# A change to a kernel

A Trainium2 kernel in raw Bass. Each change is traced through the code before it is run; then its result is given, and at the end why.

## The inputs

The reference program's inputs, by name, type and shape:

~~~text
L0_attn_x: float32 [2, 2048, 256]
L0_attn_Wqkv_w: float32 [768, 256]
L0_attn_Wqkv_b: float32 [768]
L0_attn_proj: float32 [24, 16]
L0_attn_out_w: float32 [256, 256]
L0_attn_out_b: float32 [256]
L0_ffn_cn_w1: float32 [256, 256]
L0_ffn_cn_b1: float32 [256]
L0_ffn_cn_w2: float32 [256, 128]
L0_ffn_cn_b2: float32 [128]
L0_ffn_cn_w3: float32 [128, 64]
L0_ffn_cn_b3: float32 [64]
L0_ffn_cn_w4: float32 [64, 1]
L0_ffn_cn_b4: float32 [1]
L0_ffn_gc_w1: float32 [256, 128]
L0_ffn_gc_b1: float32 [128]
L0_ffn_gc_w2: float32 [128, 64]
L0_ffn_gc_b2: float32 [64]
L0_ffn_gc_w3: float32 [64, 1]
L0_ffn_gc_b3: float32 [1]
L0_ffn_adaptive_range: float32 [1]
~~~

## The kernel

This version passes the check below. Parts that the changes do not touch are left out, as marked.

~~~python
from contextlib import ExitStack
from math import sqrt
import concourse.bass as bass
from concourse import mybir
ds = bass.ds
ALU = mybir.AluOpType
ACT = mybir.ActivationFunctionType
F32 = mybir.dt.float32
F16 = mybir.dt.float16
BF16 = mybir.dt.bfloat16
AX_X = mybir.AxisListType.X
P = 128
# ... lines 13 to 15 left out
D1, D2, D3 = 256, 128, 64
# ... lines 17 to 21 left out
HEADS, DH, FEAT = 16, 16, 24
STAGE_COLS = 4 * 512 + 8 * FEAT + 128 + 6
KEPT_COLS = 512 + 256 + 256
def macaron_kernel(nc, x_in, attn_rows, attn_kept_in, ffn_packed, out):
    BATCH, SEQ, DM = x_in.shape
    NBLK = BATCH * SEQ // P
    BLK_B = SEQ // P
    HALVES = DM // P
    TILE = 512
    TILES_B = SEQ // TILE
    BLK_T = TILE // P
    CYCLES = 3
    MCH = D1 // P
    assert HALVES == 2 and DM == 256 and D2 == P and D3 == 64 and SEQ % TILE == 0
    x_blocks = x_in.rearrange("b (n p) c -> p (b n) c", p=P)
    out_blocks = out.rearrange("b (n p) c -> p (b n) c", p=P)
    with ExitStack() as keep:
        def sb(name, shape, dt, scope=keep):
            return scope.enter_context(nc.sbuf_tensor(name, shape, dt))
        def psum(name, shape, scope, dt=F32):
            return scope.enter_context(nc.psum_tensor(name, shape, dt))
# ... lines 43 to 49 stand in the diff
        eps_col = sb("eps_col", [P, 1], F32)
        stats = sb("stats", [P, NBLK, 6], F32)
        packed = sb("packed", [P, PACKED_COLS], F32)
        def part(name):
            at, width = PACKED[name]
            return packed[:, at:at + width]
        w1 = part("w1").rearrange("p (k n) -> p k n", k=HALVES)
        w2 = part("w2").rearrange("p (k n) -> p k n", k=MCH)
# ... lines 58 to 66 left out
        x_loaded = [sem(f"x_loaded{i}", keep) for i in range(STEPS)]
        loaded = sem("loaded", keep)
        constants = sem("constants", keep)
# ... lines 70 to 75 left out
        def make_constants(pool):
            nc.gpsimd.memset(ident[:, :], 0.0).then_inc(constants, 1)
            nc.gpsimd.memset(twist_sign[:, :], 1.0).then_inc(constants, 1)
# ... lines 79 to 86 left out
        def ffn_weights(mark):
            mark(nc.vector.tensor_scalar(w1[:, 1, :], w1[:, 1, :], twist_sign[:, 0:1], None, ALU.mult))
            nc.vector.tensor_scalar(g1[:, 1, :], g1[:, 1, :], twist_sign[:, 0:1], None, ALU.mult)
            nc.vector.tensor_copy(w4_rep[:, :], w4.broadcast_to([P, P]))
            nc.vector.tensor_copy(g3_rep[:, :], g3.broadcast_to([D3, P]))
            nc.vector.tensor_scalar(b4_half[:, :], b4_half[:, :], 0.5, None, ALU.mult)
# ... lines 93 to 100 stand in the diff
            TILES = BATCH * TILES_B
            assert CYCLES == 3 and TILES_B == 4 and BATCH == 2 and MCH == HALVES == 2
            HALF = TILE // 2
# ... lines 104 to 106 left out
            assert sorted(order) == [(t, c) for t in range(TILES) for c in range(CYCLES)]
            units_at = {-1: [(0, 0), (1, 0)], 0: [(0, 1), (2, 0)], 1: [(1, 1), (3, 0)], 2: [(2, 1)], 3: [(3, 1)],
                        8: [(4, 0)], 9: [(4, 1)], 10: [(5, 0)], 11: [(5, 1)], 12: [(6, 0)], 13: [(6, 1)],
# ... lines 110 to 115 stand in the diff
            finished_at = {}
            for t in range(TILES_B):
                n = order.index((t, CYCLES - 1)) + 4
# ... lines 119 to 139 left out
            def slot(tile):
                return tile % TILES_B
            def source(blk):
                return x_tok[:, blk + (1 if first else 0), :]
# ... lines 144 to 150 stand in the diff
                c_times = sb(name + "_c_times", [P, MCH, TILE], F32, scope)
                act1 = sb(name + "_act1", [P, MCH, TILE], F32, scope)
                act2 = sb(name + "_act2", [P, TILE], F32, scope)
                act3 = sb(name + "_act3", [P, HALF], F32, scope)
                gate = sb(name + "_gate", [P, 2, TILE], F32, scope)
# ... lines 156 to 160 left out
                GAINS = TILES_B if last else 2
# ... lines 162 to 172 left out
                std = start["std"] if start else sb(name + "_std", [P, NBLK], F32, scope)
                rstd = start["rstd"] if start else sb(name + "_rstd", [P, NBLK], F32, scope)
                ps1 = psum(name + "_ps1", [P, MCH, TILE], scope)
                ps2 = psum(name + "_ps2", [P, TILE], scope)
                ps3 = psum(name + "_ps3", [P, TILE], scope)
                ps4 = psum(name + "_ps4", [P, 2, TILE], scope)
                ps_turn = psum(name + "_ps_turn", [P, 2, 2, DM], scope)
# ... lines 180 to 186 stand in the diff
                mean_parts = sem(name + "_mean_parts", scope)
                g_prod = sem(name + "_g_prod", scope)
                g_act = sem(name + "_g_act", scope)
                base_parts = sem(name + "_base_parts", scope)
                unit_done = sem(name + "_unit_done", scope)
                unit_kept = sem(name + "_unit_kept", scope)
                l2_done = sem(name + "_l2_done", scope)
                l3_done = sem(name + "_l3_done", scope)
                l4_done = sem(name + "_l4_done", scope)
                gelu1_done = sem(name + "_gelu1_done", scope)
                gelu2_done = sem(name + "_gelu2_done", scope)
                gelu3_done = sem(name + "_gelu3_done", scope)
                gate_done = sem(name + "_gate_done", scope)
                tok_done = sem(name + "_tok_done", scope)
                c_done = sem(name + "_c_done", scope)
                inner = sem(name + "_inner", scope)
                y_done = sem(name + "_y_done", scope)
                gains_done = sem(name + "_gains_done", scope)
                shift_done = sem(name + "_shift_done", scope)
                final_done = sem(name + "_final_done", scope)
                stored = [sem(f"{name}_stored{i}", scope) for i in range(2)] if last else None
                if first:
                    stage.update(yz=yz, y_next=y_next, ps1=ps1, ps2=ps2, ps3=ps3, ps4=ps4, ps_turn=ps_turn,
# ... lines 210 to 217 stand in the diff
                    return row.unsqueeze(1).broadcast_to([P, MCH, TILE])
                def quarters(rows):
                    return rows.rearrange("p (q c) -> p q c", q=4)
                with nc.Block() as block:
                    @block.tensor
                    def _(pe):
                        def fill(times, bank):
                            for _ in range(times):
                                nc.tensor.matmul(bank[:, 0:HALF], w1[:, 0, 0:P], w1[:, 0, :], start=True, stop=True)
                        def turn_normed(tile):
                            if tile >= STARTED:
# ... lines 229 to 235 stand in the diff
                                                                xn_tok(tile)[:, 2 * pair + j, h * P:(h + 1) * P],
                                                                ident[:, :])
                                m.then_inc(xn_turned, 1)
                        def global_layer(b, layer):
                            at = slice(b, b + 1)
                            bank = ps4[:, 1, HALF + 8:HALF + 9] if b == 0 else ps_turn[:, 0, 0, 0:1]
# ... lines 242 to 249 left out
                                                      stop=True) if layer == 1 else
                                     nc.tensor.matmul(bank, g3_rep[:, :], gact2[:, at], start=True,
                                                      stop=True))
# ... lines 253 to 267 stand in the diff
                            if j == 0:
                                pe.wait_ge(g_act, 3)
                            else:
# ... lines 271 to 290 left out
                        def second_layer(j):
                            for k in range(MCH):
                                pe.wait_ge(gelu1_done, MCH * j + k + 1)
                                if k == 0 and j > 0:
                                    pe.wait_ge(gelu2_done, j)
                                nc.tensor.matmul(ps2[:, :], w2[:, k, :], act1[:, k, :], start=(k == 0),
                                                 stop=(k == MCH - 1)).then_inc(l2_done, 1)
# ... lines 298 to 300 left out
                        if not start:
                            pe.wait_ge(w_ready, 1)
# ... lines 303 to 333 left out
                        if first:
                            stage["tensor"](pe)
                    @block.scalar
                    def _(act):
                        def keep_normed(tile):
                            for pair in range(2):
                                act.wait_ge(xn_turned, tile * 2 + pair + 1)
# ... lines 341 to 347 stand in the diff
                            at = slice(b, b + 1)
                            bank = ps4[:, 1, HALF + 8:HALF + 9] if b == 0 else ps_turn[:, 0, 0, 0:1]
                            act.wait_ge(g_prod, 3 * b + layer + 1)
# ... lines 351 to 357 left out
                        def deviations(part):
                            low, high = parts[part]
                            act.wait_ge(stats_done, 2 * high if first else high - (BLK_B if start else 0))
                            nc.scalar.activation(std[:, low:high], moments[:, low:high, 1], ACT.Sqrt,
                                                 bias=eps_col[:, 0:1]).then_inc(std_done, 1)
                        def keep_unit(tile, which):
                            u = unit_order.index((tile, which))
                            if tile >= TILES_B:
# ... lines 366 to 372 stand in the diff
                            if c == 0:
                                act.wait_ge(unit_kept, kept_count(tile, 0))
                            else:
                                act.wait_ge(y_done, y_count(tile, c - 1))
                            if n > 0:
                                act.wait_ge(l2_done, MCH * (n - 1) + m_ch + 1)
                            src = yz[:, slot(tile), 0, m_ch, :] if c == 0 else y_next[:, slot(tile), m_ch, :]
                            nc.scalar.activation(act1[:, m_ch, :], src, ACT.Gelu,
                                                 bias=b1[:, m_ch:m_ch + 1]).then_inc(gelu1_done, 1)
                        def gates(j):
                            tile, c = order[j]
                            act.wait_ge(l4_done, j + 1)
                            if c < CYCLES - 1:
# ... lines 386 to 388 left out
                                nc.scalar.activation(gate[:, i % 2, :].rearrange("p (h q) -> p h q", h=2), ps4[:, :, 0:HALF],
                                                     ACT.Tanh, bias=b4_half[:, 0:1], scale=0.5).then_inc(gate_done, 1)
                            nc.scalar.activation(t_tok[:, tile, c, :].rearrange("p (h i) -> p h i", h=2), ps4[:, :, HALF:HALF + 2],
                                                 ACT.Tanh, bias=b4_half[:, 0:1], scale=0.5).then_inc(tok_done, 1)
                        def shift(tile, blocks=range(BLK_T)):
# ... lines 394 to 396 left out
                            for i in blocks:
                                old, new = quarters(source(tile * BLK_T + i)), quarters(shifted[:, tile % SHIFTS, i, :])
                                for at, bias in ((slice(0, None, 3), 3), (slice(1, 3), 4)):
                                    nc.scalar.activation(new[:, at, :], old[:, at, :], ACT.Identity,
                                                         bias=gains[:, tile % GAINS, bias, i:i + 1],
                                                         scale=gains[:, tile % GAINS, 0, i:i + 1]).then_inc(shift_done, 1)
# ... lines 403 to 417 left out
                        for n in range(JOBS + 4):
# ... lines 419 to 436 left out
                            if 1 <= n < JOBS + 1:
                                j = n - 1
                                act.wait_ge(l2_done, MCH * (j + 1))
# ... lines 440 to 460 left out
                    if first:
                        @block.gpsimd
                        def _(pool):
                            make_constants(pool)
                            pool.wait_ge(xn_ready, TILES_B)
# ... lines 466 to 468 left out
                    def _(dve):
                        marks = [0]
                        def mark(ins):
                            marks[0] += 1
                            ins.then_inc(inner, 1)
                            return marks[0]
                        def statistics_of(low, high):
                            if first:
                                for blk in range(low, high):
                                    if blk % BLK_T == 0:
                                        dve.wait_ge(x_loaded[blk // BLK_T], 16)
                                    nc.vector.bn_stats(stats[:, blk, :], source(blk)).then_inc(stats_done, 1)
                                dve.wait_ge(stats_done, low + high)
                            for blk in range(low, high):
                                nc.vector.bn_aggr(moments[:, blk, :], stats[:, blk, :]).then_inc(stats_done, 1)
                        def deviations(part):
                            low, high = parts[part]
                            dve.wait_ge(std_done, part + (0 if start else 1))
                            nc.vector.reciprocal(rstd[:, low:high], std[:, low:high]).then_inc(rstd_done, 1)
                        def normalise(tile):
# ... lines 489 to 492 left out
                            for i in range(BLK_T):
                                blk = tile * BLK_T + i
# ... lines 495 to 502 stand in the diff
                                "p h (n two) -> p h n two", two=2)[:, :, :, 0]
                            nc.vector.tensor_reduce(mean[:, :, b:b + 1], sums, AX_X, ALU.add).then_inc(mean_parts, 1)
# ... lines 505 to 515 left out
                        def rotate(j):
# ... lines 517 to 520 left out
                            if marks[0]:
                                dve.wait_ge(inner, marks[0])
# ... lines 523 to 529 left out
                            dve.wait_ge(inner, moved)
                            if c == 0:
                                if tile in (2, 3):
                                    dve.wait_ge(xn_turned, 2 * TILES)
                                if tile >= TILES_B:
                                    dve.wait_ge(gelu1_done, MCH * (order.index((tile - TILES_B, 2)) + 1))
# ... lines 536 to 538 left out
                                dve.wait_ge(inner, moved)
                                mark(nc.vector.tensor_tensor(z, z, c_times[:, :, :], ALU.subtract))
                            else:
                                dve.wait_ge(gelu1_done, MCH * (order.index((tile, 1)) + 1))
                                nc.vector.tensor_tensor(new, new, c_times[:, :, :], ALU.add).then_inc(y_done, 1)
                        def first_couplings(j):
# ... lines 545 to 550 left out
                            if marks[0]:
                                dve.wait_ge(inner, marks[0])
# ... lines 553 to 555 left out
                            dve.wait_ge(inner, both)
                            product = mark(tt(kept, c_tok[:, 0, :], c_tok[:, 1, :], ALU.mult))
                            mark(tt(total, c_tok[:, 0, :], c_tok[:, 1, :], ALU.add))
                            dve.wait_ge(inner, product)
                            shares = mark(ts(kept, kept, -1.0, 1.0, ALU.mult, ALU.add))
                            dve.wait_ge(inner, shares)
                            scaled = mark(tt(out[:, 0:2, :], pair_tok[:, :, :],
                                             turn_tok[:, 0:1, :].broadcast_to([P, 2, BLK_T]), ALU.mult))
                            dve.wait_ge(inner, scaled)
                            moved = mark(tt(pair_tok[:, :, :], out[:, 0:2, :],
                                            moments[:, blks, 0:1].rearrange("p b a -> p a b").broadcast_to([P, 2, BLK_T]), ALU.mult))
                            dve.wait_ge(inner, moved)
                            mark(tt(out[:, 2, :], total, kept, ALU.subtract))
                            mark(tt(out[:, 3, :], total, kept, ALU.add))
                        def last_coupling(j):
# ... lines 571 to 575 left out
                            dve.wait_ge(inner, marks[0])
                            c3 = mark(ts(c_tok[:, 2, :], t_tok[:, tile, 2, :], gain[:, 0:1], base[:, b:b + 1], ALU.mult, ALU.add))
                            dve.wait_ge(inner, c3)
# ... lines 579 to 581 left out
                            dve.wait_ge(inner, third)
# ... lines 583 to 585 left out
                            dve.wait_ge(inner, beta_done)
                            ts(minus_beta, beta, -1.0, None, ALU.mult).then_inc(gains_done, 1)
                        def finish(tile, blocks=range(BLK_T)):
                            if last and tile >= 2:
                                dve.wait_ge(stored[tile % 2], 16 * (tile // 2))
                            for i in blocks:
                                blk = tile * BLK_T + i
                                dve.wait_ge(shift_done, 2 * blk + 2)
# ... lines 594 to 596 left out
                                for k, (at, other, factor) in enumerate(pieces if blk % 2 == 0 else pieces[::-1]):
                                    if 2 * blk + k > 1:
                                        dve.wait_ge(final_done, 2 * blk + k - 1)
# ... lines 600 to 602 left out
                        if first:
                            statistics_of(*parts[0])
                            statistics_of(*parts[1])
                            deviations(0)
                            normalise(0)
                            dve.wait_ge(loaded, 16)
# ... lines 609 to 631 stand in the diff
                        for n in range(2, JOBS + 4):
                            for tile in norm_at.get(n, []):
# ... lines 634 to 641 stand in the diff
                                    stage["aggregate"](dve, TILES_B - 1)
                                    stage["features_low"](dve)
                                first_couplings(order.index((tile, 1)))
                            if first and n == JOBS:
# ... lines 646 to 683 left out
                    if last:
                        @block.sync
                        def _(sp):
                            for k in range(TILES):
                                parts_of_tile = [range(0, BLK_T)] if k < TILES - 1 else [range(0, 2), range(2, BLK_T)]
                                for blocks in parts_of_tile:
                                    low, high = blocks[0], blocks[-1] + 1
                                    sp.wait_ge(final_done, 2 * (k * BLK_T + high))
                                    sp.dma_start(out_blocks[:, k * BLK_T + low:k * BLK_T + high, :],
                                                 finals[:, k % 2, low:high, :]).then_inc(stored[k % 2], 16)
                            sp.wait_ge(stored[0], 16 * TILES // 2)
                            sp.wait_ge(stored[1], 16 * (TILES // 2 + 1))
        STRIP = 32
# ... lines 697 to 700 left out
        X_SCALE = sqrt(SCALE)
        FSCALE = 4096.0
        UNSCALE = 1.0 / (FSCALE * FSCALE)
        WSCALE = 64.0
        LOCAL_SHARE = 1.0 - SCALE
        assert DH == 16 and FEAT == 24 and GROUPS == 4 and PER_G == 4
        def first_ffn_and_attention():
            with ExitStack() as scope:
                w_v = [sb(f"w_v_{part}", [P, HALVES, DM], F16, scope) for part in ("high", "low")]
                w_qf = [sb(f"w_qf_{part}", [P, HALVES, HEADS * FEAT], F16, scope) for part in ("high", "low")]
                attn_kept = sb("attn_kept", [P, KEPT_COLS], F32, scope)
# ... lines 712 to 719 stand in the diff
                log_k = nc.dram_tensor("log_k", (NBLK // BLK_T, P, GROUPS, TILE), F32, kind="Internal").ap()
                neg_kmax = sb("neg_kmax", [P, NBLK, GROUPS], F32, scope)
                g_base = sb("g_base", [P, NBLK, HEADS], F32, scope)
# ... lines 723 to 729 left out
                def projections(outer):
# ... lines 731 to 743 left out
                    w_q = [sb(f"w_q_{part}", [P, HALVES, DM], F16, outer) for part in ("high", "low")]
                    w_k = [sb(f"w_k_{part}", [P, HALVES, DM], F16, outer) for part in ("high", "low")]
# ... lines 746 to 765 left out
                    def S(name):
                        return sem("s_" + name, outer)
# ... lines 768 to 862 left out
                    def low_parts(pool):
                        for n in range(STAGES):
                            for ready, high, source, part in ((k_low_ready, k_high_ready, k32(n), 1), (q_low_ready, q_high_ready, q32(), 3)):
                                pool.wait_ge(high, n + 1)
                                if n >= 2:
                                    pool.wait_ge(split_stored[n % 2], 16 * 12 * (n // 2))
                                nc.gpsimd.tensor_tensor(split[:, n % 2, part, :, :], source, split[:, n % 2, part - 1, :, :],
                                                        ALU.subtract).then_inc(ready, 1)
# ... lines 871 to 877 left out
                                m = nc.tensor.matmul(stage["ps1"][:, k, i * HALF_HEADS * FEAT:(i + 1) * HALF_HEADS * FEAT],
                                                     wq_rows[:, i, k * P:(k + 1) * P], flat_proj, start=True, stop=True)
# ... lines 880 to 884 left out
                            m = nc.tensor.matmul(stage["ps1"][:, 0, i * HALF_HEADS * FEAT:(i + 1) * HALF_HEADS * FEAT],
                                                 bq_rep[:, i, :], flat_proj, start=True, stop=True)
                        m.then_inc(feat_product, 1)
                    def weights_high(act, i):
                        act.wait_ge(loaded, 32)
                        nc.scalar.activation((w_q, w_k, w_v)[i][0][:, :, :], wT[i], ACT.Copy, scale=SCALES[i]).then_inc(high_kept, 1)
                    def features_high(act):
                        for k in range(HALVES):
                            act.wait_ge(feat_product, k + 1)
                            nc.scalar.activation(w_qf[0][:, k, :], stage["ps1"][:, k, 0:HEADS * FEAT], ACT.Copy,
                                                 scale=X_SCALE * WSCALE).then_inc(high_kept, 1)
# ... lines 896 to 912 left out
                    def weights_low(dve, i):
                        pair = (w_q, w_k, w_v)[i]
                        dve.wait_ge(high_kept, i + 1)
                        nc.vector.scalar_tensor_tensor(pair[1][:, :, :], wT[i], SCALES[i], pair[0][:, :, :], ALU.mult, ALU.subtract)
                    def features_low(dve):
                        for k in range(HALVES):
                            dve.wait_ge(high_kept, 3 + k + 1)
                            low = nc.vector.scalar_tensor_tensor(w_qf[1][:, k, :], stage["ps1"][:, k, 0:HEADS * FEAT],
# ... lines 921 to 924 left out
                        nc.vector.tensor_scalar(b_qf[:, :], stage["ps1"][:, 0, 0:HEADS * FEAT], X_SCALE, None, ALU.mult)\
# ... lines 926 to 933 left out
                                    m = nc.tensor.transpose(stage["ps_turn"][:, pair, j, h * P:(h + 1) * P],
                                                            xn_tok(n)[:, 2 * pair + j, h * P:(h + 1) * P], ident[:, :])
# ... lines 936 to 958 left out
                                nc.tensor.matmul(stage["ps_turn"][:, 0, :, :].rearrange("p j c -> p (j c)"), w_k[0][:, 0, 0:P],
                                                 x_high[:, 0, 0:TILE], start=True, stop=True)
# ... lines 961 to 997 left out
                        nc.tensor.matmul(stage["ps1"][:, 0, 0:BATCH * HEADS], ones_sq[:, :],
                                         one_row[:, :, :, :].rearrange("p b g r -> p (b g r)"), start=True,
                                         stop=True).then_inc(spread, 1)
                        fill(11)
                    def deviations(act, part):
                        low, high = std_parts[part]
# ... lines 1004 to 1015 left out
                    def on_scalar(act, shift):
# ... lines 1017 to 1024 left out
                        def high(n, which):
# ... lines 1026 to 1050 left out
                    def aggregate(dve, tile):
                        for blk in range(tile * BLK_T, (tile + 1) * BLK_T):
                            nc.vector.bn_stats(stats[:, blk, :], x_tok[:, blk, :]).then_inc(stats_done, 1)
                        dve.wait_ge(stats_done, (tile + 1) * BLK_T)
                        for blk in range(tile * BLK_T, (tile + 1) * BLK_T):
                            nc.vector.bn_aggr(moments[:, blk, :], stats[:, blk, :]).then_inc(aggregated, 1)
                    def reciprocals(dve, part):
                        low, high = std_parts[part]
                        dve.wait_ge(std_done, part + 1)
                        nc.vector.reciprocal(rstd[:, low:high], std[:, low:high]).then_inc(rstd_done, 1)
                        dve.wait_ge(rstd_done, part + 1)
                    def normalise(dve, n):
# ... lines 1063 to 1066 left out
                        for j in range(BLK_T):
                            blk = n * BLK_T + j
# ... lines 1069 to 1071 left out
                    def x_lows(dve, n):
                        for pair in range(2):
                            dve.wait_ge(x_high_ready, 2 * n + pair + 1)
                            at = (n * BLK_T + 2 * pair) * P
                            nc.vector.tensor_tensor(x_low[:, :, at:at + 2 * P].rearrange("p h (j c) -> p h j c", j=2),
                                                    stage["ps_turn"][:, pair, :, :].rearrange("p j (h c) -> p h j c", h=HALVES),
                                                    x_high[:, :, at:at + 2 * P].rearrange("p h (j c) -> p h j c", j=2),
                                                    ALU.subtract).then_inc(x_low_ready, 1)
# ... lines 1080 to 1152 left out
                def attention_blocks(outer, start):
# ... lines 1154 to 1177 left out
                    with ExitStack() as scope:
                        q_parts = [sb(f"q_{part}", [P, 3, GROUPS, P], F16, scope) for part in ("high", "low")]
# ... lines 1180 to 1193 left out
                        qf_parts = [sb(f"qf_{part}", [P, 2, GROUPS, P], F16, scope) for part in ("high", "low")]
# ... lines 1195 to 1201 left out
                        state = sb("kv_state", [P, GROUPS, STRIP], F32, scope)
# ... lines 1203 to 1212 left out
                        pairs = [psum(f"pair{i}", [P, 2, 512], scope) for i in range(3)]
                        ps_local = psum("ps_local", [P, GROUPS * P], scope)
                        ps_global = psum("ps_global", [P, GROUPS * P], scope)
                        Q_PAIR, K_PAIR, F_PAIR = (0, 0, 2, 2), (1, 1, 0, 0), (2, 2, 1, 1)
                        SUM_PAIR, VALUE_PAIR, OUT_PAIR, TURN_PAIR, MAX_PAIR = 0, 2, 0, 1, 2
                        PASSES = ((0, x_high), (1, x_high), (0, x_low))
# ... lines 1219 to 1226 stand in the diff
                        qf_exp_ready, qf_pad_ready = S("qf_exp_ready"), S("qf_pad_ready")
                        log_loaded = S("log_loaded")
                        kf_exp_ready, kf32_ready, kf_high_ready, kf_low_ready = S("kf_exp_ready"), S("kf32_ready"), S("kf_high_ready"), S("kf_low_ready")
                        turned, qf32_ready, kf_tok_ready = S("turned"), S("qf32_ready"), S("kf_tok_ready")
                        qf_high_ready, qf_low_ready = S("qf_high_ready"), S("qf_low_ready")
                        qs_product, qs_max = S("qs_product"), S("qs_max")
                        lift_arg_ready, lift_exp_ready = S("lift_arg_ready"), S("lift_exp_ready")
# ... lines 1234 to 1240 left out
                        r_ready, ctx_parts, ctx_ready = S("r_ready"), S("ctx_parts"), S("ctx_ready")
# ... lines 1242 to 1248 left out
                        def row_of(n):
                            return x_tok[:, n:n + 1, :].rearrange("p a c -> p (a c)")
                        with nc.Block() as block:
                            @block.gpsimd
                            def _(pool):
                                def low_key_features(n):
# ... lines 1255 to 1258 left out
                                    nc.gpsimd.tensor_tensor(kf_low[:, n % RING, :, :], kf32[:, :, :],
                                                            kf_high[:, n % RING, :, :], ALU.subtract).then_inc(kf_low_ready, 1)
                                def shift_features(n):
                                    pool.wait_ge(qf_max_ready, n + 1)
                                    nc.gpsimd.tensor_tensor(qf_tok[:, :, :], qf_tok[:, :, :],
                                                            qf_max[:, :].unsqueeze(2).broadcast_to([P, HEADS, FEAT]),
                                                            ALU.subtract).then_inc(qf_shifted, 1)
                                def low_features(n):
                                    pool.wait_ge(qf_high_ready, n + 1)
                                    wait(pool, f_product, GROUPS * (n - 1))
                                    nc.gpsimd.tensor_tensor(qf_low[:, n % 2, :, :], qf32[:, n % 2, :, :],
                                                            qf_high[:, n % 2, :, :], ALU.subtract).then_inc(qf_low_ready, 1)
                                def output_bias(n):
                                    nc.gpsimd.tensor_tensor(row_of(n), row_of(n), b_o[:, :], ALU.add).then_inc(x_biased, 1)
# ... lines 1273 to 1284 left out
                            def _(sp):
# ... lines 1286 to 1309 left out
                                sp.wait_ge(log_loaded, 16 * NBLK)
# ... lines 1311 to 1594 left out
                            def _(act):
# ... lines 1596 to 1620 left out
                                def turned_features(n):
# ... lines 1622 to 1628 left out
                                    nc.scalar.activation(kf_tok[:, n % 3, :], dst[:, 1, :], ACT.Copy).then_inc(kf_tok_ready, 1)
# ... lines 1630 to 1650 left out
                                def place_maxima(n):
                                    act.wait_ge(max_turned, n + 1)
                                    wait(act, max_placed, 16 * n)
                                    nc.scalar.activation(max_rows[:, :], pairs[MAX_PAIR][:, 1, :].bitcast(BF16)[0:HEADS, 0:P],
                                                         ACT.Copy).then_inc(max_rows_ready, 1)
# ... lines 1656 to 1660 left out
                                def keep_sums(n):
                                    act.wait_ge(local_done, 2 * (n + 1))
                                    wait(act, sums_turned, n)
                                    nc.scalar.activation(sums[:, 0, :], ps_local[:, :], ACT.Copy).then_inc(local_kept, 1)
                                    act.wait_ge(global_done, 2 * (n + 1))
                                    nc.scalar.activation(sums[:, 1, :], ps_global[:, :], ACT.Copy).then_inc(global_kept, 1)
# ... lines 1667 to 1693 left out
                                act.wait_ge(next_counted, 1)
                                nc.scalar.activation(start["std"][:, 0:BLK_B], start["moments"][:, 0:BLK_B, 1], ACT.Sqrt,
                                                     bias=eps_col[:, 0:1]).then_inc(next_std, 1)
                                context_turned(LAST, TURN_PAIR)
                            @block.vector
                            def _(dve):
# ... lines 1700 to 1773 left out
                                def normalise(n, pair):
# ... lines 1775 to 1801 left out
                                    nc.vector.tensor_tensor(ctx[:, :], flat(ctx_a[:, :, :]), ctx[:, :], ALU.add)\
                                        .then_inc(ctx_ready, 1)
                                def add_output(n, pair):
                                    dve.wait_ge(y_product, n + 1)
                                    dve.wait_ge(x_biased, n + 1)
# ... lines 1807 to 1817 stand in the diff
                                    dve.wait_ge(next_rstd, 1)
                                    for tile in range(2):
                                        rows = start["y_next"][:, 2 + tile, :, :].rearrange("p m (i c) -> p (m i) c", c=DM)
                                        for i in range(BLK_T):
                                            blk = tile * BLK_T + i
                                            nc.vector.tensor_scalar(rows[:, i, :], x_tok[:, blk, :], start["moments"][:, blk, 0:1],
# ... lines 1824 to 1830 stand in the diff
                                    if now:
                                        maximum(s, 0)
                                        values(s)
# ... lines 1834 to 1923 left out
~~~

## The check

Each version is built for the chip and then run in the instruction-level simulator with its race detector on. The run must end, and the outputs must be finite and agree with the reference within bounds. A version can fail by a data race, a semaphore race, a deadlock, NaN or inf, wrong values, a read of memory that it has not written, or a refusal by the build. The simulator fills memory that was never written with NaN and refuses most reads of bytes that still belong to an earlier tile.

## Change 1, to the kernel above

~~~diff
--- before.py
+++ after.py
@@ -43,7 +43,10 @@
         def sem(name, scope):
             return scope.enter_context(nc.semaphore(name))
         x_tok = sb("x_tok", [P, NBLK + 1, DM], F32)
-        xn_ch = sb("xn_ch", [P, HALVES, NBLK * P], F32)
+        x_parts = sb("x_parts", [P, HALVES, 2 * NBLK * P], F16)
+        x_high, x_low = x_parts[:, :, 0:NBLK * P], x_parts[:, :, NBLK * P:2 * NBLK * P]
+        W1_SCALE = 64.0
+        w1_parts = sb("w1_parts", [P, 3, 2, D1], F16)
         ident = sb("ident", [P, P], F32)
         twist_sign = sb("twist_sign", [P, 1], F32)
         ones_col = sb("ones_col", [P, 1], F32)
@@ -93,8 +96,7 @@
             nc.vector.tensor_scalar(gb3_half[:, :], gb3_half[:, :], 0.5, None, ALU.mult)
             mark(nc.vector.tensor_scalar(gain[:, :], rng[:, :], 0.3, None, ALU.mult))
         def starting_arrays(scope):
-            return dict(w1_neg=sb("ffn2_w1_neg", [P, D1], F32, scope),
-                        y_next=sb("ffn2_y_next", [P, TILES_B, MCH, TILE], F32, scope),
+            return dict(y_next=sb("ffn2_y_next", [P, TILES_B, MCH, TILE], F32, scope),
                         moments=sb("ffn2_moments", [P, NBLK, 2], F32, scope),
                         std=sb("ffn2_std", [P, NBLK], F32, scope), rstd=sb("ffn2_rstd", [P, NBLK], F32, scope))
         def ffn(name, first, last, stage=None, start=None):
@@ -110,6 +112,7 @@
                         14: [(7, 0)], 15: [(7, 1)]}
             unit_order = [u for n in sorted(units_at) for u in units_at[n]]
             norm_at = {2: [4], 3: [5, 6], 4: [7]}
+            lows_at = {3: ((4,), (5, 6)), 5: ((7,), ())}
             GLOBAL_STEPS = ((0, 1, 2), (7, 8, 9))
             STD_STEP = 1
             WEIGHT_STEPS = (5, 6, 7)
@@ -144,7 +147,6 @@
             with ExitStack() as scope:
                 STARTED = 2 if start else 0
                 start = start or {}
-                w1_neg = start["w1_neg"] if start else sb(name + "_w1_neg", [P, D1], F32, scope)
                 yz = sb(name + "_yz", [P, TILES_B, 2, MCH, TILE], F32, scope)
                 y_next = start["y_next"] if start else sb(name + "_y_next", [P, TILES_B, MCH, TILE], F32, scope)
                 c_now = sb(name + "_c_now", [P, TILE], F32, scope)
@@ -180,7 +182,8 @@
                 stats_done = sem(name + "_stats_done", scope)
                 std_done = sem(name + "_std_done", scope)
                 rstd_done = sem(name + "_rstd_done", scope)
-                w_ready = sem(name + "_w_ready", scope)
+                w_ready = sem(name + "_w_ready", scope) if first else None
+                xn_low_kept = sem(name + "_xn_low_kept", scope)
                 xn_ready = sem(name + "_xn_ready", scope)
                 xn_turned = sem(name + "_xn_turned", scope)
                 xn_kept = sem(name + "_xn_kept", scope)
@@ -210,8 +213,8 @@
                                  units=MCH * len(unit_order), unit_done=unit_done, unit_kept=unit_kept, jobs=JOBS,
                                  tok_done=tok_done, gate_done=gate_done, gates=len(rotated), g_act=g_act,
                                  gelu1_done=gelu1_done, gelus=MCH * JOBS)
-                def state(h, tile):
-                    return xn_ch[:, h, tile * TILE:(tile + 1) * TILE]
+                def state(part, h, tile):
+                    return (x_high, x_low)[part][:, h, tile * TILE:(tile + 1) * TILE]
                 def xn_tok(tile):
                     return y_next[:, 2 + tile % 2, :, :].rearrange("p m (i c) -> p (m i) c", c=DM)
                 def wide(row):
@@ -229,7 +232,7 @@
                                 pe.wait_ge(xn_ready, tile + 1 - STARTED)
                             for pair in range(2):
                                 if tile > 0:
-                                    pe.wait_ge(xn_kept, 4 * (tile - 1) + 2 * pair + 2)
+                                    pe.wait_ge(xn_low_kept, 4 * (tile - 1) + 2 * pair + 2)
                                 for j in range(2):
                                     for h in range(HALVES):
                                         m = nc.tensor.transpose(ps_turn[:, pair, j, h * P:(h + 1) * P],
@@ -253,15 +256,17 @@
                             m.then_inc(g_prod, 1)
                         def unit(tile, which):
                             u = unit_order.index((tile, which))
-                            terms = ([(w1[:, 0, :], 0), (w1[:, 1, :], 1)] if which == 0
-                                     else [(w1[:, 0, :], 1), (w1_neg[:, :], 0)])
+                            terms = ((0, 0), (1, 1)) if which == 0 else ((0, 1), (2, 0))
+                            passes = [(w, 0, h, part) for w, h in terms for part in (0, 1)] + [(w, 1, h, 0) for w, h in terms]
                             pe.wait_ge(xn_kept, 4 * (tile + 1))
                             for m_ch in range(MCH):
                                 if u > 0:
                                     pe.wait_ge(unit_kept, MCH * (u - 1) + m_ch + 1)
-                                for i, (w, h) in enumerate(terms):
-                                    m = nc.tensor.matmul(ps1[:, m_ch, :], w[:, m_ch * P:(m_ch + 1) * P],
-                                                         state(h, tile), start=(i == 0), stop=(i == 1))
+                                for i, (w, x_part, h, w_part) in enumerate(passes):
+                                    if i == 4 and m_ch == 0:
+                                        pe.wait_ge(xn_low_kept, 4 * (tile + 1))
+                                    m = nc.tensor.matmul(ps1[:, m_ch, :], w1_parts[:, w, w_part, m_ch * P:(m_ch + 1) * P],
+                                                         state(x_part, h, tile), start=(i == 0), stop=(i == 5))
                                 m.then_inc(unit_done, 1)
                         def gate_product(j):
                             pe.wait_ge(gelu3_done, j + 1)
@@ -341,7 +346,7 @@
                                 blk = tile * BLK_T + 2 * pair
                                 for h, scale in ((0, ones_col), (1, twist_sign)):
                                     nc.scalar.activation(
-                                        xn_ch[:, h, blk * P:(blk + 2) * P].rearrange("p (j c) -> p j c", j=2),
+                                        x_high[:, h, blk * P:(blk + 2) * P].rearrange("p (j c) -> p j c", j=2),
                                         ps_turn[:, pair, :, h * P:(h + 1) * P], ACT.Identity, scale=scale[:, 0:1],
                                         accum_out=block_sums[:, h, blk:blk + 1]).then_inc(xn_kept, 1)
                         def global_activation(b, layer):
@@ -366,7 +371,8 @@
                                 act.wait_ge(y_done, y_count(tile - TILES_B, 1))
                             for m_ch in range(MCH):
                                 act.wait_ge(unit_done, MCH * u + m_ch + 1)
-                                nc.scalar.activation(yz[:, slot(tile), which, m_ch, :], ps1[:, m_ch, :], ACT.Copy)\
+                                nc.scalar.activation(yz[:, slot(tile), which, m_ch, :], ps1[:, m_ch, :], ACT.Copy,
+                                                     scale=1.0 / W1_SCALE)\
                                     .then_inc(unit_kept, 1)
                         def first_gelu(n, m_ch):
                             tile, c = order[n]
@@ -495,8 +501,24 @@
                                 t = nc.vector.tensor_scalar(xn_tok(tile)[:, i, :], source(blk), moments[:, blk, 0:1],
                                                             rstd[:, blk:blk + 1], ALU.subtract, ALU.mult)
                             t.then_inc(xn_ready, 1)
-                        def negate_weights():
-                            nc.vector.tensor_scalar(w1_neg[:, :], w1[:, 1, :], -1.0, None, ALU.mult).then_inc(w_ready, 1)
+                        def split_weights():
+                            high = mark(nc.vector.tensor_scalar(w1_parts[:, 0:2, 0, :], w1, W1_SCALE, None, ALU.mult))
+                            dve.wait_ge(inner, high)
+                            low = mark(nc.vector.scalar_tensor_tensor(w1_parts[:, 0:2, 1, :], w1, W1_SCALE, w1_parts[:, 0:2, 0, :],
+                                                                      ALU.mult, ALU.subtract))
+                            dve.wait_ge(inner, low)
+                            nc.vector.tensor_scalar(w1_parts[:, 2, :, :], w1_parts[:, 1, :, :], -1.0, None, ALU.mult)\
+                                .then_inc(w_ready, 1)
+                        def low_normed(tile):
+                            for pair in range(2):
+                                blk = tile * BLK_T + 2 * pair
+                                dve.wait_ge(xn_kept, 4 * tile + 2 * pair + 2)
+                                for h, scale in ((0, ones_col), (1, twist_sign)):
+                                    at = (slice(None), h, slice(blk * P, (blk + 2) * P))
+                                    nc.vector.scalar_tensor_tensor(
+                                        x_low[at].rearrange("p (j c) -> p j c", j=2), ps_turn[:, pair, :, h * P:(h + 1) * P],
+                                        scale[:, 0:1], x_high[at].rearrange("p (j c) -> p j c", j=2), ALU.mult, ALU.subtract)\
+                                        .then_inc(xn_low_kept, 1)
                         def mean_of(b):
                             dve.wait_ge(xn_kept, 4 * TILES_B * (b + 1))
                             sums = block_sums[:, :, b * BLK_B:(b + 1) * BLK_B].rearrange(
@@ -609,23 +631,30 @@
                             dve.wait_ge(constants, 3)
                             ffn_weights(mark)
                             dve.wait_ge(inner, marks[0])
-                            negate_weights()
+                            split_weights()
                             statistics_of(*parts[2])
                             deviations(1)
                             normalise(1)
+                            low_normed(0)
                             statistics_of(*parts[3])
                             deviations(2)
                             normalise(2)
+                            low_normed(1)
                             deviations(3)
                             normalise(3)
+                            low_normed(2)
                             low, high = parts[4]
                             statistics_of(low, low + 2 * BLK_T)
+                            low_normed(3)
                             mean_of(0)
                             statistics_of(low + 2 * BLK_T, high)
                         else:
                             for tile in range(STARTED, TILES_B):
                                 normalise(tile)
+                                low_normed(tile - STARTED)
                             statistics_of(*parts[1])
+                            for tile in range(TILES_B - STARTED, TILES_B):
+                                low_normed(tile)
                             mean_of(0)
                         base_of(0)
                         deviations(len(parts) - 1)
@@ -634,8 +663,12 @@
                                 normalise(tile)
                             if n == GLOBAL_STEPS[1][0] - 1:
                                 mean_of(1)
+                            for tile in lows_at.get(n, ((), ()))[0]:
+                                low_normed(tile)
                             if 3 <= n < JOBS + 3 and order[n - 3][1] < CYCLES - 1:
                                 rotate(n - 3)
+                            for tile in lows_at.get(n, ((), ()))[1]:
+                                low_normed(tile)
                             for tile in couplings_at.get(n, []):
                                 if first and tile == TILES_B:
                                     dve.wait_ge(final_done, 2 * BLK_T * TILES_B)
@@ -712,8 +745,6 @@
                 w_o = attn_kept[:, 0:HALVES * DM].rearrange("p (k n) -> p k n", k=HALVES)
                 b_v, b_o = attn_kept[:, 2 * DM:3 * DM], attn_kept[:, 3 * DM:4 * DM]
                 b_qf = sb("b_qf", [P, HEADS * FEAT], F32, scope)
-                x_parts = xn_ch[:, :, :].bitcast(F16)
-                x_high, x_low = x_parts[:, :, 0:NBLK * P], x_parts[:, :, NBLK * P:2 * NBLK * P]
                 STRIPS = (NBLK // BLK_T, PER_G, 2, DH, 2, HALVES, TILE)
                 k_dram = nc.dram_tensor("k_strips", STRIPS, F16, kind="Internal").ap()
                 q_dram = [nc.dram_tensor(f"q_strips_{part}", STRIPS, F16, kind="Internal").ap() for part in ("high", "low")]
@@ -1219,8 +1250,7 @@
                         def S(name):
                             return sem("a_" + name, scope)
                         cleared = S("cleared")
-                        rows_counted, next_counted = S("rows_counted"), S("next_counted")
-                        next_std, next_rstd = S("next_std"), S("next_rstd")
+                        next_counted, next_std, next_rstd = S("next_counted"), S("next_std"), S("next_rstd")
                         qk_loaded = [S(f"qk_loaded{i}") for i in range(3)]
                         vq_product, v_ready, qf_ready = S("vq_product"), S("v_ready"), S("qf_ready")
                         qf_max_ready, qf_shifted, g_scale_ready = S("qf_max_ready"), S("qf_shifted"), S("g_scale_ready")
@@ -1807,11 +1837,10 @@
                                     nc.vector.tensor_tensor(row_of(n), pairs[pair][:, 1, 0:DM], row_of(n), ALU.add)\
                                         .then_inc(y_ready, 1)
                                 def next_moments():
-                                    dve.wait_ge(rows_counted, BLK_B)
+                                    dve.wait_ge(ctx_ready, BLK_B + 1)
                                     for blk in range(BLK_B):
                                         a = nc.vector.bn_aggr(start["moments"][:, blk, :], stats[:, blk, :])
                                     a.then_inc(next_counted, 1)
-                                    nc.vector.tensor_scalar(start["w1_neg"][:, :], w1[:, 1, :], -1.0, None, ALU.mult)
                                 def next_rows():
                                     dve.wait_ge(next_std, 1)
                                     nc.vector.reciprocal(start["rstd"][:, 0:BLK_B], start["std"][:, 0:BLK_B]).then_inc(next_rstd, 1)
@@ -1824,7 +1853,7 @@
                                                                     start["rstd"][:, blk:blk + 1], ALU.subtract, ALU.mult)
                                 def statistics(n):
                                     dve.wait_ge(y_ready, n + 1)
-                                    nc.vector.bn_stats(stats[:, n, :], row_of(n)).then_inc(rows_counted, 1)
+                                    nc.vector.bn_stats(stats[:, n, :], row_of(n))
                                 dve.wait_ge(cleared, 3)
                                 for s in range(NBLK + 1):
                                     now, before, older = s <= LAST, s - 1, s - 2
~~~

### Trace

1. The hunks in order.
 - `xn_ch` (F32, [128, 2, 4096]) becomes `x_parts` (F16, [128, 2, 8192]) with views `x_high` and `x_low`. `w1_parts` F16 [128, 3, 2, 256] is added.
 - `w1_neg` leaves `starting_arrays` and `ffn`.
 - `lows_at` is added. `w_ready` exists only for `first`, and the semaphore `xn_low_kept` is new.
 - `state` takes a part. `turn_normed` waits on `xn_low_kept`.
 - `unit` runs six F16 matmuls into `ps1`. `keep_normed` writes `x_high`. `keep_unit` scales by 1/64.
 - `split_weights` and `low_normed` are new on the vector engine; `split_weights` is called in the first prologue, `low_normed` in both prologues and in the loop.
 - The projections lose their local `x_parts`.
 - `rows_counted` goes, and `next_moments` waits on `ctx_ready` instead.

2. Size and shape. `x_parts` takes 2·8192·2 = 32768 bytes per partition and the old `xn_ch` took 2·4096·4 = 32768. `w1_parts` adds 3·2·256·2 = 3072, and one `w1_neg` of 1024 goes in each phase. The growth is about 2 KiB. The total cannot be formed from the printed lines.

3. Is the algebra right? `split_weights` writes high = F16(64·w1), then low = 64·w1 − high. Plane 2 is −1 times both parts of plane 1, as `w1_neg` was −w1[:, 1]. For `which` = 0 the terms are (0,0),(1,1). For 1 they are (0,1),(2,0), meaning w1[0] with half 1 and −w1[1] with half 0. The passes are (w,0,h,0),(w,0,h,1) for both terms, making indices 0 to 3, then (w,1,h,0), making 4 and 5. `start` falls on 0 and `stop` on 5. The dropped low×low product is about 2^-22 relative. `keep_unit` undoes 64 before `b1` enters in `first_gelu`. The values agree with the old product.

4. Are the weight parts ordered? `mark` increments `inner`, and `dve.wait_ge(inner, high)` and `dve.wait_ge(inner, low)` precede the dependent instructions. The third instruction increments `w_ready`, on which the PE waits under `if not start`. In the second FFN `start` is a non-empty dict, so the `None` semaphore is not touched there. `w1_parts` lies in the outer scope and was filled by the first FFN.

5. Are `low_normed`'s operands legal? `ps_turn` is its one PSUM tensor input, `x_high` is in SBUF, and the scalar is a [P,1] pointer. The Trainium skill's PSUM page allows VectorE one PSUM tensor input. The output is F16 in SBUF. `ones_col` is already read by ScalarE before the `xn_kept` increment that the vector engine awaits. `accum_out` still goes to `block_sums`, and the ScalarE pages describe it as a sum of the fp32 results.

6. Can `ps_turn` collide? Pair p holds 2·256 fp32 = one 2 KiB bank. For tile 0 pair 0, ScalarE raises `xn_kept` to 2 and then the vector engine reads. ScalarE meanwhile moves to pair 1, another bank. The PE rewrites pair 0 for tile 1 after `xn_low_kept` ≥ 4·0+0+2 = 2, when both low reads have completed, and those followed both ScalarE reads. For tile 7 pair 1 the wait is 4·6+2+2 = 28, all of tile 6. The global layer for b = 1 writes `ps_turn[:, 0, 0, 0:1]`. Its input starts with `mean_of(1)` at n = 6, after `low_normed(7)` at n = 5 in the same strict-FIFO queue, so the bank is free.

7. Does the first prologue deadlock? Vector order is: normalise 0, split, statistics of part 2, normalise 1, low 0, statistics of part 3, normalise 2, low 1, normalise 3, low 2, part of the later statistics, low 3, `mean_of(0)`. Low 0 needs turn 0 and keep 0. Turn 1 needs low 0, low 1 needs keep 1, turn 2 needs low 1, and so on, each one earlier in the vector order. `unit(0, 0)` waits at its fifth pass for 4, which is low 0, and `unit(1, 0)` for 8, low 1. The scalar prologue is left out: a deviation of part 3 placed before keep 0 would close a cycle, while a keep one or two parts behind does not. Low 3 asks for the same `xn_kept` 16 that `mean_of(0)` already asked for next to it.

8. The second prologue: normalise 2, low 0, normalise 3, low 1, statistics, low 2, low 3. Tiles 0 and 1 are already in `y_next`, so turn 0 needs no vector work, and turn 1 needs only low 0. Tile 2's transpose needs low 1, which is ahead of low 2. The scalar order of the second deviations against keep 0 and keep 1 is again unseen.

9. The loop. n = 2: normalise 4. n = 3: normalise 5 and 6, low 4, rotate 0, low 5, low 6. n = 4: normalise 7, rotate 1. n = 5: low 7, rotate 2. Turn 4 needs low 3, from the prologue. Turn 5 needs low 4, turn 6 needs low 5, and turn 7 needs low 6. Rotate for tiles 2 and 3 waits for `xn_turned` 16, which turn 7 supplies after low 6 at n = 3. So low 6 could not have been later than that rotate, and it is not. What remains is whether turn 6 and keep 6 are issued without needing rotate 1. Those lines are left out. `units_at` needs tile 4 only at step 8.

10. Does the projection stage overwrite `x_high` or `x_low` while units still read them? Its transposes of tiles 1 to 7 are in the stage's tensor work, and `stage["tensor"](pe)` comes after the PE loop and thus after every unit; those of tile 0 are issued in the PE loop at n = JOBS + 1, after the last unit at n = 15. The page states that matmuls complete in program order, so the `x_high` copies that follow those transposes follow all unit reads. `x_lows` waits for `x_high_ready`. This closes even though tile positions in bytes have moved. The second FFN writes these arrays in its own block, after the attention's.

11. `next_moments`: is `bn_stats` of block 15 complete before `bn_aggr`? BLK_B is 16 (four tiles of four blocks). The new wait is `ctx_ready` ≥ 17, raised by a vector `tensor_tensor`, presumably the context of block 16. ScalarE and VectorE queues are strict FIFO, so completion of that instruction covers any earlier `bn_stats`. The fence works if `statistics(15)` stands before the seventeenth context instruction, but not if it stands between it and `next_moments`. The loop body that fixes this order is left out. `BLK_B + 1` rather than `BLK_B` suits a place one block later. The old `rows_counted` has no remaining printed use.

12. Correction to step 11's scope: `next_moments` cannot hang by lack of increments if it is called after context 16 in the same queue. Called before it, the vector engine would wait on its own later work. This also rests on the unseen order.

13. Weighing: no certain fault appears in the printed lines. The riskiest new access is the vector read of `ps_turn` in `low_normed`, closed by `pe.wait_ge(xn_low_kept, 4 * (tile - 1) + 2 * pair + 2)`. The residual risks are the unseen scalar order (deadlock) and the `ctx_ready` fence (race). The forecast is a pass.

Verdict before the run: it passes the check (chance of passing: 75 in 100).

### Result

The version passed the check. It also gave the right result on a Trainium2 chip.

## Why change 1 passed

A near version failed with a data race:

~~~text
PsumBankConflict: PSUM bank conflict (core 0): DVE READ(ffn1_ps_turn) and the earlier Activation READ(ffn1_ps_turn) both use PSUM bank 6, partitions 0-31, and nothing orders them: the earlier instruction is Activation instruction #4 and engine DVE is only synchronized with Activation instructions through #3.
Prior Instruction I-1369 : ACT Activation out=[dt.float16@x_parts_set+8192:[[16384, 128], [1, 256]], dt.float32@ffn1_block_sums_set+32:[[64, 128], [1, 1]]] in=[dt.float32@ffn1_ps_turn_set+128:[[1024, 128], [256, 2], [1, 128]], 0, dt.float32@twist_sign_set:[[1, 128], [1, 1]], 0] func=ActivationFunctionType.Identity  update:S[ffn1_xn_kept]++1
[cut]
~~~

From that version to this one:

~~~diff
--- before.py
+++ after.py
@@ -513,7 +513,7 @@
                             for pair in range(2):
                                 blk = tile * BLK_T + 2 * pair
+                                dve.wait_ge(xn_kept, 4 * tile + 2 * pair + 2)
                                 for h, scale in ((0, ones_col), (1, twist_sign)):
                                     at = (slice(None), h, slice(blk * P, (blk + 2) * P))
-                                    dve.wait_ge(xn_kept, 4 * tile + 2 * pair + h + 1)
                                     nc.vector.scalar_tensor_tensor(
                                         x_low[at].rearrange("p (j c) -> p j c", j=2), ps_turn[:, pair, :, h * P:(h + 1) * P],
~~~

The near version breaks on the bank that `low_normed` shares with `keep_normed`. Each pair of `ps_turn` is 2·256 fp32, one 2 KiB bank, and ScalarE reads it twice: h = 0, then h = 1, with one `xn_kept` increment each. VectorE now reads the same bank. What keeps it right is `dve.wait_ge(xn_kept, 4 * tile + 2 * pair + 2)`, placed before the `h` loop: VectorE starts only after both ScalarE reads have completed.

The near version waited inside the loop for `4 * tile + 2 * pair + h + 1`. For tile 0, pair 0, h = 0 that is 1, so the second ScalarE read could still run. The message shows ScalarE's read I-1369: `ps_turn` offset 128 and `block_sums` offset 32 mean h = 1, pair 0, tile 0. It is Activation instruction #4, while DVE was synchronized only through #3. The columns differ; the bank is one.

The deciding rule is the Trainium skill's PSUM page: two engines on one bank × quadrant collide, reads against reads included. The message agrees. The later overwrite by PE is held by `pe.wait_ge(xn_low_kept, 4 * (tile - 1) + 2 * pair + 2)`. The chip run of the final version gave the right result; no chip run of the near version is shown.

The trace in hindsight. Step 6 decided it: `xn_kept` reaches 2 before the vector read, while ScalarE moves to another bank. It did not spell out that two reads alone collide.

Step 13 is false in "closed by `pe.wait_ge(xn_low_kept": that line orders the PE rewrite after the vector reads, not the vector read after ScalarE's reads of the same tile. That ScalarE–VectorE pair is closed by the `xn_kept` wait ending in `+ 2`.

Step 1 is false in "The projections lose their local `x_parts`": it was local to `first_ffn_and_attention`, above `def projections(outer)`.

Steps 7 and 8 left the scalar order open, step 9 the issue of turn 6 and keep 6, and steps 11 and 12 the place of `next_moments`. The result settles these for the checked run: no deadlock and no reported race. Those orders are still not visible in the printed lines.

To carry over. When a second engine is added as a reader of a PSUM bank, check that its waits cover every access the first engine makes to that bank × quadrant that is not itself ordered after the new read, reads and other columns included, not just the columns it needs.
